# Windowed attention, depthwise convolution, GELU and quantised 3x3 convolutions with batch normalisation

A Trainium2 kernel in Tile, and a series of changes to it. Each change is traced through the code, then its result is given.

The kernel walks over bands of 16 image rows, nine per image, and computes nine attention windows in each band. Beside each window `beside` places steps of other work: layer norms and projections of neighbouring bands, and depthwise convolution steps taken from the list `todo`. Projected rows go to the DRAM buffers `y2_d`, are loaded back in row groups for the convolution, and leave as `cv_d` plus statistics in `st0`. DMAs collected by `store` are issued by `flush`, which `run` calls after each step for the entries that were there before that step. Semaphores follow from the recorded order of accesses to each tile, DRAM tiles included, and the second half of the last image is convolved by `conv_rest` before the batch normalisations and 3x3 convolutions.

## The inputs

The reference program's inputs, by name, type and shape:

~~~text
x: float32 [4, 128, 128, 128]
L0_conv_ln1_g: float32 [128]
L0_conv_ln1_b: float32 [128]
L0_conv_w_qkv: float32 [128, 384]
L0_conv_w_out: float32 [128, 128]
L0_conv_b_out: float32 [128]
L0_conv_ln2_g: float32 [128]
L0_conv_ln2_b: float32 [128]
L0_conv_w_p0: float32 [128, 256]
L0_conv_b_p0: float32 [256]
L0_conv_dw_k: float32 [256, 1, 5, 5]
L0_conv_bn_g: float32 [256]
L0_conv_bn_b: float32 [256]
L0_conv_w_p2: float32 [256, 128]
L0_conv_b_p2: float32 [128]
L1_conv_w1: float32 [128, 128, 3, 3]
L1_conv_w2: float32 [128, 128, 3, 3]
L1_conv_gamma1: float32 [128]
L1_conv_beta1: float32 [128]
L1_conv_gamma2: float32 [128]
L1_conv_beta2: float32 [128]
~~~

## The kernel

This version passes the check below. Parts that the changes do not touch are left out, as marked.

~~~python
from contextlib import ExitStack, nullcontext
import concourse.bass as bass
import concourse.tile as tile
from concourse import bass_isa, mybir
from concourse.masks import make_identity
from concourse._compat import with_exitstack
F32 = mybir.dt.float32
F8 = mybir.dt.float8e4
AF = mybir.ActivationFunctionType
ALU = mybir.AluOpType
AX = mybir.AxisListType
P = 128
HEADS = 4
HD = P // HEADS
RS = 16
STEP = RS - 2
NR = (P - RS) // STEP + 1
NT = RS * RS
RB = 4
LB = 8
NBLK = P // RB
NU2 = NBLK // 2
QW = P + 2
LN_EPS = 1e-5
BN_EPS = 1e-5
ROUND = 12582912.0
N_TAPS = 25
MAX_SCORE = 64.0
GR = 16
CW = P // 2
KD = 2 * (GR + 4)
NCK = 8
NG = P // GR + 1
UW = 4 * NG * CW - CW
MANUAL = {mybir.EngineType.PE, mybir.EngineType.Activation, mybir.EngineType.DVE, mybir.EngineType.SP}
def row_chunks(start, stop, n=RB):
    return [(r, min(n, stop - r)) for r in range(start, stop, n)]
# ... lines 38 to 65 left out
):
    nc = tc.nc
    B = x.shape[0]
    PSUM = bass.MemoryType.PSUM
    tag = "s" if safe else "f"
    const = ctx.enter_context(tc.tile_pool(name=f"const_{tag}", bufs=1))
    dram = ctx.enter_context(
        tc.tile_pool(name=f"dram_{tag}", bufs=1, space=bass.MemoryType.DRAM)
    )
    xf_d = [dram.tile([P, P * P], F32, name=f"xf_d{b}") for b in range(B)]
    y2_d = [dram.tile([2 * GR, 2 * P, NG, CW], F32, name=f"y2_d{b}") for b in range(B - 1)]
    y2_d.append(dram.tile([P + 4, 2, 2 * P, CW], F32, name=f"y2_d{B - 1}"))
    cv_d = [dram.tile([P // GR, 2 * P, GR * P], F32, name=f"cv_d{b}") for b in range(B)]
    dw_d = dram.tile([2 * NCK, KD, 3, 16 * 32], F32, name="dw_d")
    pad_d = dram.tile([2 * GR + 3, 7, 2 * P], F32, name="pad_d")
    band_d = dram.tile([32, 3, KD, 2 * P], F32, name="band_d")
    c1_d = [dram.tile([P, P * P], F32, name=f"c1_d{b}") for b in range(B - 1)]
    id_d = [dram.tile([P, P * P], F32, name=f"id_d{b}") for b in range(B)]
    vectors, used = const.tile([P, 25], F32, name="vectors"), [0]
    def vector(v, name):
        n = v.shape[0] // P
        t = vectors[:, used[0] : used[0] + n]
        used[0] += n
        nc.sync.dma_start(out=t, in_=v.rearrange("(h p) -> p h", p=P))
        return t
    nc.scalar.preload_act_table_set("natural_log_exp_and_others")
    ident = const.tile([P, P], F32, name="ident")
    make_identity(nc, ident)
    ones = const.tile([P, HD], F32, name="ones")
# ... lines 95 to 98 left out
    wqkv = const.tile([P, 3 * P], F32, name="wqkv")
    nc.sync.dma_start(out=wqkv, in_=w_qkv)
    g1, b1 = vector(ln1_g, "g1"), vector(ln1_b, "b1")
    wo = const.tile([P, P], F32, name="wo")
# ... lines 103 to 105 left out
    wp0 = const.tile([P, 2, P], F32, name="wp0")
    nc.sync.dma_start(out=wp0, in_=w_p0.rearrange("p (h m) -> p h m", h=2))
    bp0 = vector(b_p0, "bp0")
    with (
        tc.tile_pool(name=f"prep_{tag}", bufs=1) as prep,
        tc.tile_pool(name=f"ps_p_{tag}", bufs=1, space=PSUM) as ps_p,
    ):
        center = prep.tile([P, P], F32, name="center")
        nc.vector.tensor_scalar(center, ident, -1.0 / P, None, ALU.add)
        nc.vector.tensor_scalar(wqkv[:, :P], wqkv[:, :P], float(HD) ** -0.5, None, ALU.mult)
        pb = ps_p.tile([P, 8], F32, name="pb")
        nc.tensor.matmul(pb[:, 0:1], wqkv[:, :P], b1, start=True, stop=True)
        nc.vector.tensor_copy(qb, pb[:, 0:1])
        bv = prep.tile([P, 1], F32, name="bv")
# ... lines 120 to 128 left out
        for w in (wqkv, wp0.rearrange("p h m -> p (h m)")):
            n = w.shape[1]
            pw = ps_p.tile([P, 3 * P], F32, name="pw")
# ... lines 132 to 137 left out
    stp = sctx.enter_context(tc.tile_pool(name=f"st0_{tag}", bufs=1))
    st0 = stp.tile([P, NCK, 2, 4, len(units), 6], F32, name="st0")
    mvp = stp.tile([P, 2, NCK * 2 * 4], F32, name="mvp")
    def chunk_stats(k):
        flat = st0[:, k].rearrange("p a j n s -> p (a j) (n s)")
        for m in range(8):
            nc.vector.bn_aggr(mvp[:, :, 8 * k + m], flat[:, m, :])
    with ExitStack() as actx:
        pool = lambda name, bufs, **k: actx.enter_context(
            tc.tile_pool(name=f"{name}_{tag}", bufs=bufs, **k)
# ... lines 148 to 156 left out
        pool = lambda name, bufs: bctx.enter_context(tc.tile_pool(name=f"{name}_{tag}", bufs=bufs))
        xp, yp, sums = pool("xp", 2), pool("yp", 2), pool("sums", 1)
        att, attn_t, attn_v = pool("att", 2 if safe else 4), pool("attn_t", 2), pool("attn_v", 2)
        y2t = [[y2p.tile([P, RB, 2, CW], F32, name=f"y2_{h}{n}") for n in range(2)] for h in range(2)]
        stores = []
        xb, xr, yr, qs, kr, ob = {}, {}, {}, {}, {}, {}
        def scratch(n):
            return up.tile([P, UW], F32, name="u")[:, :n]
        def band_matrices():
            held = {}
            def zeros():
                zero = scratch(28 * CW)
                nc.gpsimd.memset(zero, 0.0)
                held["taps"] = taps = scratch(2 * P)[:N_TAPS]
                nc.sync.dma_start(out=taps, in_=dw_k.rearrange("c o i j -> (o i j) c"))
                n = (2 * GR + 3) * 7 * 2 * P // P
                nc.sync.dma_start(
                    out=pad_d.rearrange("y x c -> (y x c)").rearrange("(p n) -> p n", p=P),
                    in_=zero[:, :n],
                )
                held["zero"] = zero
            def edge(b, m, n, g):
                if b == B - 1:
                    d = y2_d[b][P + 2 :] if g else y2_d[b][0:2]
                    out = d.rearrange("r e c x -> (r e c x)").rearrange("(p n x) -> p n x", p=P, x=CW)
                else:
                    out = bass.AP(
                        y2_d[b].tensor, y2_d[b][m, 0, g, 0:1].offset,
                        [[n * NG * CW, P], [NG * CW, n], [1, CW]],
                    )
                nc.sync.dma_start(
                    out=out, in_=held["zero"][:, : n * CW].rearrange("p (n x) -> p n x", x=CW)
                )
            def padded_taps():
                for dy in range(5):
                    nc.sync.dma_start(
                        out=pad_d[GR - 1 + dy, 1:6, :], in_=held["taps"][5 * dy : 5 * dy + 5, :]
                    )
            def by_outputs(ro):
                for eo in range(2):
                    nc.sync.dma_start(
                        out=band_d[2 * ro + eo].rearrange("s (r e) c -> s r (e c)", e=2),
                        in_=bass.AP(
                            pad_d.tensor,
                            pad_d[GR - 1 - ro, 1 - eo, 0:1].offset,
                            [[4 * P, 3], [7 * 2 * P, GR + 4], [1, 4 * P]],
                        ),
                    )
            def load(c, s):
                by_m = scratch(32 * 64)[:KD].rearrange("p (m c) -> p m c", m=32)
                nc.sync.dma_start(
                    out=by_m, in_=band_d[:, s, :, c : c + 64].rearrange("m p c -> p m c")
                )
                held[c, s] = by_m
# ... lines 211 to 224 left out
            def several(*steps):
                def run_all():
                    for s in steps:
                        s()
                return run_all
# ... lines 230 to 243 left out
        def quantised(n, w):
            q = const.tile([P, 9, P], F8, name=f"wq{n}")
            ks = const.tile([P, 1], F32, name=f"kscale{n}")
            wq.append(q)
            kscale.append(ks)
            held = {}
            def load():
                held["w"] = scratch(9 * P)
                nc.sync.dma_start(out=held["w"], in_=w)
            def largest():
                am = small.tile([P, 1], F32, name="am", bufs=2)
                nc.vector.tensor_reduce(am, held["w"], AX.X, ALU.max, apply_absolute_value=True)
                held["row"] = row = rowp.tile([4, 256], F32, name="row")
                store(row[0:1, :P].rearrange("a p -> p a"), am)
            def spread():
                row = held["row"]
                held["am"] = dev.tile([P, 256], F32, name="rstd")[:, :P]
                nc.sync.dma_start(out=held["am"], in_=bass.AP(row.tensor, row.offset, [[0, P], [1, P]]))
            def scales():
                alpha = held["alpha"] = small.tile([P, 1], F32, name="alpha", bufs=2)
                nc.vector.tensor_reduce(alpha, held["am"], AX.X, ALU.max)
                nc.vector.tensor_scalar(alpha, alpha, 1e-12, None, ALU.add)
                nc.vector.tensor_scalar(ks, alpha, 1.0 / 105.0, None, ALU.mult)
                held["ra"] = small.tile([P, 1], F32, name="ra", bufs=2)
                nc.vector.reciprocal(held["ra"], alpha)
            def clip():
                nc.vector.tensor_scalar(held["w"], held["w"], held["ra"], 1.0, ALU.mult, ALU.min)
            def widen():
                nc.vector.tensor_scalar(held["w"], held["w"], -1.0, 7.0, ALU.max, ALU.mult)
            def to_int():
                nc.vector.tensor_scalar(held["w"], held["w"], ROUND, None, ALU.add)
            def to_f8():
                nc.vector.tensor_scalar(
                    q.rearrange("p t o -> p (t o)"), held["w"], ROUND, None, ALU.subtract, saturate=False
                )
            def clip_all():
                scales()
                clip()
            return [load, largest, spread, clip_all, widen, to_int, to_f8]
        def selector(room):
            sel = room[:, : 4 * P].rearrange("p (q m) -> p q m", m=P)
            firsts = ident[:, 0:P:32]
            nc.vector.tensor_copy(
                sel, bass.AP(firsts.tensor, firsts.offset, [firsts.ap[0], firsts.ap[1], [0, P]])
            )
            return sel
        def normalise(src, n, sel=None):
            held = {}
            w = n // 4
            def squares():
                held["sq"] = sq = work.tile([P, LB * P], F32, name="sq")
                nc.scalar.activation(sq[:, :n], src(), AF.Square)
            def variance():
                ps = ps_m.tile([P, 2, 256], F32, name="pm")
# ... lines 298 to 303 left out
                held["rstd"] = rstd = dev.tile([P, 256], F32, name="rstd")
# ... lines 305 to 310 left out
            def deviation():
                rstd = held.pop("rstd")[:, :w]
                nc.scalar.activation(rstd, rstd, AF.Ln, bias=eps_t)
                nc.scalar.activation(rstd, rstd, AF.Exp, scale=-0.5)
                if sel is not None:
                    held["rstd"] = rstd
                    return
                held["row"] = row = rowp.tile([4, 256], F32, name="row")
                nc.scalar.dma_start(out=row[:, :w], in_=rstd[0:P:32, :])
            def spread():
                if sel is not None:
                    rstd = held.pop("rstd")
                    held["all"] = [ps_m.tile([P, 2, n // 4], F32, name="pm") for _ in range(2)]
# ... lines 324 to 327 left out
                    held["xn"] = xnp.tile([P, LB * P], F32, name="xn")
                    return
                row = held.pop("row")
                held["xn"] = xn = xnp.tile([P, LB * P], F32, name="xn")
# ... lines 332 to 335 left out
            def scaled():
                xn = held.pop("xn")
                halves = [xn[:, hh * n // 2 : (hh + 1) * n // 2] for hh in range(2)]
                for hh, t in enumerate(halves):
                    by = held["all"][hh].rearrange("p q w -> p (q w)") if sel is not None else t
                    nc.vector.tensor_tensor(t, by, src()[:, hh * n // 2 : (hh + 1) * n // 2], ALU.mult)
                return halves
            return squares, variance, deviation, spread, scaled
        def store(out, in_):
            stores.append((out, in_))
        def flush(n, engine=nc.sync):
            for out, in_ in stores[:n]:
                engine.dma_start(out=out, in_=in_)
            del stores[:n]
        def product(out, w, v):
            for q in range(4):
                m = slice(32 * q, 32 * q + 32)
                nc.tensor.matmul(out[m], w[:, m], v, start=True, stop=True)
        def rows_of(t, r, n):
            return t[:, r : r + n, :].rearrange("p r c -> p (r c)")
        def windows(a, n):
            a = a[:, : n * P]
            return bass.AP(a.tensor, a.offset, [a.ap[0], [STEP, NR], [P, n], [1, RS]])
        def load_rows(pool, name, t, r, n):
            b, i = bands[t]
            xt = pool.tile([P, LB * P], F32, name=name)
            nc.sync.dma_start(
                out=xt[:, : n * P].rearrange("p (r c) -> p r c", c=P),
                in_=x[b, :, i * STEP + r : i * STEP + r + n, :],
            )
            return xt
        def row_blocks(t):
            return row_chunks(0 if bands[t][1] == 0 else 2, RS, LB)
        def load_ahead(t, n):
            if t + 1 < len(bands):
                nxt = row_blocks(t + 1)[n]
                xb[t + 1, nxt[0]] = load_rows(xp, "xt", t + 1, *nxt)
        def ln1_begin(t):
            b, i = bands[t]
            qs[t] = yp.tile([P, RS, P], F32, name="q")
            if i:
                nc.gpsimd.tensor_copy(rows_of(qs[t], 0, 2), rows_of(qs[t - 1], RS - 2, 2))
            for held, name in ((yr, "yr"), (kr, "kr")):
                held[t] = yp.tile([P, NR, RS, RS], F32, name=name)
# ... lines 380 to 383 left out
        def ln1_chunks(t, sel=None):
            chunks = []
            for at, (r, n) in enumerate(row_blocks(t)):
# ... lines 387 to 398 left out
                def project(m, hh, r=r, n=n // 2, held=held):
                    r = r + hh * n
                    pm = ps_m.tile([P, 512], F32, name="pm")
# ... lines 402 to 413 left out
        def post_begin(t):
            b, i = bands[t]
            rows = RS if i == NR - 1 else STEP
            o = ob[t]
            if i:
                nc.gpsimd.tensor_tensor(o[:, 0:2, :], o[:, 0:2, :], ob[t - 1][:, RS - 2 :, :], ALU.add)
                nc.gpsimd.tensor_scalar(o[:, 0:2, :], o[:, 0:2, :], 0.5, 1.0, ALU.mult, ALU.mult)
            seam = o[:, :rows, STEP : STEP * NR].rearrange("p r (j c) -> p r j c", c=STEP)[:, :, :, 0:2]
            nc.gpsimd.tensor_scalar(seam, seam, 0.5, 1.0, ALU.mult, ALU.mult)
        def finished(t):
            return row_chunks(0, RS if bands[t][1] == NR - 1 else STEP, LB)
        def fetch(t, n):
            xr[t, n] = load_rows(rp, "xr", t, *finished(t)[n])
        def post_chunks(t, sel=None):
            b, i = bands[t]
            chunks = []
            for at, (r, n) in enumerate(finished(t)):
# ... lines 431 to 434 left out
                def project(hh, r=r, n=n, at=at, held=held):
                    if hh == 0:
                        held["xf"] = xfp.tile([P, LB * P], F32, name="xf")
                    px = slice(hh * n // 2 * P, (hh + 1) * n // 2 * P)
                    pm = ps_m.tile([P, 512], F32, name="pm")
# ... lines 440 to 449 left out
                def second(held=held, scaled=scaled):
                    held["xn"] = scaled()
                def p0(h, hh, r=r, n=n // 2, held=held):
                    row = i * STEP + r + hh * n
                    pm = ps_m.tile([P, 512], F32, name="pm")
# ... lines 455 to 484 left out
            return chunks
        def weights(wt, k, jj, n, dma):
            for half in range(2):
                dma(
                    out=wt[64 * half : 64 * half + KD].rearrange("p s c m -> p s (c m)"),
                    in_=dw_d[2 * k + half, :, :, 256 * jj : 256 * (jj + n)],
                )
        def depthwise(outs, wt, ut, n):
            for j in range(n // 4):
                for s, (a, z) in ((1, (0, CW)), (0, (1, CW)), (2, (0, CW - 1))):
                    for half in range(2):
                        hs = slice(64 * half, 64 * half + KD)
                        for q in range(4):
                            c = 4 * j + q
                            nc.tensor.matmul(
                                outs[half][32 * q : 32 * q + 32, j, :, a:z],
                                wt[hs, s, c, :], ut[hs, :, c, a + s - 1 : z + s - 1],
                                start=(s == 1), stop=(s == 2),
                            )
        def input_of(b, g, ng, ch, n, a, z):
            return bass.AP(
                y2_d[b].tensor,
                y2_d[b][GR * g + a, 0, ch, 0:1].offset,
                [[2 * P * CW, 2 * (z - a)], [GR * 2 * 2 * P * CW, ng], [1, n * CW]],
            )
        def conv_steps(n, ahead=2):
            b, g0, ng = units[n]
            nc_ = min(8, 32 // ng)
            tiles = [(k, jj, c) for k in range(NCK) for jj in range(2) for c in range(0, 8, nc_)]
            steps, U, W = [], {}, {}
            nj = nc_ // 4
            def load(at):
                k, jj, c = tiles[at]
                if c == 0:
                    W[k, jj] = up.tile([P, 3, 8, 32], F32, name="w")
                    weights(W[k, jj], k, jj, 1, nc.sync.dma_start)
                if b < B - 1:
                    t = scratch(UW)
                    U[at] = bass.AP(t.tensor, t.offset, [t.ap[0], [CW, ng], [NG * CW, nc_], [1, CW]])
                    for a, z in ((0, GR), (GR, GR + 4)):
                        for half, engine in enumerate((nc.sync, nc.scalar)):
                            src = y2_d[b][0, 32 * k + 16 * half + 8 * jj + c, 0, 0:1].offset
                            engine.dma_start(
                                out=t[64 * half + 2 * a : 64 * half + 2 * z],
                                in_=bass.AP(
                                    y2_d[b].tensor, src + (CW if a else 0),
                                    [[2 * P * NG * CW, 2 * (z - a)], [1, UW]],
                                ),
                            )
                    return
                ut = scratch(ng * nc_ * CW)
                U[at] = ut = ut.rearrange("p (g c x) -> p g c x", g=ng, c=nc_)
                for half in range(2):
                    ch = 32 * k + 16 * half + 8 * jj + c
                    for a, z in ((0, GR), (GR, GR + 4)):
                        nc.sync.dma_start(
                            out=ut[64 * half + 2 * a : 64 * half + 2 * z].rearrange(
                                "p g c x -> p g (c x)"
                            ),
                            in_=input_of(b, g0, ng, ch, nc_, a, z),
                        )
            def products(at):
                k, jj, c0 = tiles[at]
                ut, wt = U.pop(at), W[k, jj]
                if tail:
                    pc = score_banks(at, ng)
                else:
                    pc = [ps_m.tile([P, nj, ng, CW], F32, name="pm") for _ in range(2)]
                depthwise(pc, wt[:, :, c0:], ut, nc_)
                return pc
            def results(at, pc):
                k, jj, c0 = tiles[at]
                for half in range(2):
                    cv = cp.tile([P, nj, ng, CW], F32, name="c")
                    nc.scalar.copy(
                        cv.rearrange("p j g x -> p (j g x)"), pc[half].rearrange("p j g x -> p (j g x)")
                    )
                    for j in range(nj):
                        nc.vector.bn_stats(
                            st0[:, k, half, 2 * jj + c0 // 4 + j, n, :], cv[:, j].rearrange("p g x -> p (g x)")
                        )
                        ch = 32 * k + 16 * half + 8 * jj + c0 + 4 * j
                        store(
                            bass.AP(
                                cv_d[b].tensor,
                                cv_d[b][g0, ch, 0:1].offset,
                                [[CW, P], [2 * P * GR * P, ng], [1, CW]],
                            ),
                            cv[:, j],
                        )
            def begin():
                for at in range(ahead):
                    load(at)
            steps.append(begin)
            for at in range(len(tiles)):
                def one(at=at):
                    if at + ahead < len(tiles):
                        load(at + ahead)
                    while pending:
                        pending.pop(0)()
                    pc = products(at)
                    if tail:
                        pending.append(lambda: results(at, pc))
                    else:
                        results(at, pc)
                steps.append(one)
            return steps
        def score_banks(at, ng):
            sc = ps_s.tile([P, 2, 2, NT], F32, name=f"sc{at % 2}")
            return [
                sc[:, half].rearrange("p a n -> p (a n)").rearrange("p (j g x) -> p j g x", g=ng, x=CW)
                for half in range(2)
            ]
        def conv_rest(n, pool):
            b, g0, ng = units[n]
            tiles = [(k, jj) for k in range(NCK) for jj in range(2)]
            ahead = 6
            U, W = {}, {}
            def load(at, a, z, g, m):
                k, jj = tiles[at]
                for half, engine in enumerate((nc.sync, nc.gpsimd)):
                    engine.dma_start(
                        out=U[at][64 * half + 2 * a : 64 * half + 2 * z, g : g + m].rearrange(
                            "p g c x -> p g (c x)"
                        ),
                        in_=input_of(b, g0 + g, m, 32 * k + 16 * half + 8 * jj, 8, a, z),
                    )
            def begin(at):
                U[at] = pool.tile([P, ng, 8, CW], F32, name="ur", bufs=ahead)
                W[at] = pool.tile([P, 3, 8, 32], F32, name="wr", bufs=ahead)
                weights(W[at], *tiles[at], 1, nc.gpsimd.dma_start)
            for at in range(ahead):
                begin(at)
                load(at, 0, GR, 0, ng - 1)
                load(at, GR, GR + 4, 0, ng - 2)
            def step(at):
                k, jj = tiles[at]
                pc = score_banks(at, ng)
                depthwise(pc, W[at], U[at], 8)
                for half in range(2):
                    cv = cp.tile([P, 2, ng, CW], F32, name="c")
                    nc.scalar.copy(
                        cv.rearrange("p j g x -> p (j g x)"), pc[half].rearrange("p j g x -> p (j g x)")
                    )
                    for j in range(2):
                        nc.vector.bn_stats(
                            st0[:, k, half, 2 * jj + j, n, :], cv[:, j].rearrange("p g x -> p (g x)")
                        )
                        (nc.sync, nc.scalar)[half].dma_start(
                            out=bass.AP(
                                cv_d[b].tensor,
                                cv_d[b][g0, 32 * k + 16 * half + 8 * jj + 4 * j, 0:1].offset,
                                [[CW, P], [2 * P * GR * P, ng], [1, CW]],
                            ),
                            in_=cv[:, j],
                        )
            def run_all():
                for at in range(ahead):
                    load(at, 0, GR, ng - 1, 1)
                    load(at, GR, GR + 4, ng - 2, 2)
                for at in range(len(tiles)):
                    step(at)
                    if at % 2:
                        chunk_stats(at // 2)
                    if at + ahead < len(tiles):
                        begin(at + ahead)
                        load(at + ahead, 0, GR, 0, ng)
                        load(at + ahead, GR, GR + 4, 0, ng)
            return run_all
        def attention(t):
            b, i = bands[t]
            S = {}
            def begin():
                ob[t] = op.tile([P, RS, P], F32, name="ob")
            def queries(j, hs, r=0, n=RS):
                return qs[t][hs, r : r + n, j * STEP : j * STEP + RS]
            def region(src, j):
                return src[t][:, j].rearrange("p r c -> p (r c)")
            def values_in(j):
                two = range(j, min(j + 2, NR))
                pv = ps_m.tile([P, 2, 2, P], F32, name="pm")
# ... lines 666 to 670 left out
                v = attn_v.tile([P, 2, 2, P], F32, name="v")
# ... lines 672 to 674 left out
            def scores(j):
                sc = [ps_s.tile([P, 2, 2, NT], F32, name=f"sc{p}") for p in range(2)]
# ... lines 677 to 685 left out
                for p in range(2):
                    pt = att.tile([P, 2, 2, NT], F32, name="pt")
                    nc.scalar.activation(pt, sc[p], AF.Exp)
                    S["pt", j].append(pt)
            def halves(j):
                S["sm", j] = []
                for p in range(2):
                    sm = sums.tile([P, 2, NT], F32, name=f"sm{p}")
                    pt = S["pt", j][p]
                    add = nc.vector.tensor_tensor if p else nc.gpsimd.tensor_tensor
                    add(sm, pt[:, :, 0, :], pt[:, :, 1, :], ALU.add)
                    S["sm", j].append(sm)
            def scores_safe(j):
                S["pt", j] = [att.tile([P, 2, 2, NT], F32, name="pt") for p in range(2)]
                qt = attn_t.tile([P, NT], F32, name="rd")
# ... lines 701 to 703 left out
                for h in range(HEADS):
                    hs = slice(h * HD, (h + 1) * HD)
                    sc = ps_s.tile([P, 2, 2, NT], F32, name=f"sc{h % 2}")
# ... lines 707 to 712 left out
                    nmax = small.tile([P, 2], F32, name="nmax")
                    nc.vector.tensor_reduce(nmax, sc[:, 0], AX.X, ALU.max, negate=True)
                    pr = attn_t.tile([P, 2, NT], F32, name="pr")
                    den = small.tile([P, 2], F32, name="den")
# ... lines 717 to 732 left out
            def values(j):
                pt, v = S.pop(("pt", j)), S.pop(("v", j))
                po = ps_o.tile([P, 2, NT], F32, name="po")
# ... lines 736 to 751 left out
                part = attn_t.tile([P, RS, 2], F32, name="part")
# ... lines 753 to 756 left out
                else:
                    rd = sums.tile([P, NT], F32, name="rd")
# ... lines 759 to 763 left out
                if j:
                    seam = o[:, :, j * STEP : j * STEP + 2]
                    nc.gpsimd.tensor_tensor(seam, seam, part, ALU.add)
            begin()
            if safe:
                return scores_safe, lambda j: None, values_in, values
            return scores, halves, values_in, values
        def beside(t, sel=None):
            one = list(early) if t else ln1_chunks(1)
            early[:] = ln1_chunks(t + 2) if t + 2 < T else []
            two = post_chunks(t - 1, sel) if t else []
            had = len(todo)
            if t >= 2:
                b, i = bands[t - 2]
                if i == NR - 1 and b < B - 1:
                    todo.extend(conv_steps(b))
                    share[0] = NR if b < B - 2 else 5
                elif b == B - 1 and i == 4:
                    todo.extend(conv_steps(B - 1))
                    share[0] = 7
            fresh = len(todo) > had
            n = len(todo) // share[0] if fresh else -(-len(todo) // max(share[0], 1))
            conv = [todo.pop(0) for _ in range(n if t < T else 0)]
            share[0] -= 1
            a1, a2 = one if one else ([None] * 9,) * 2
            b1, b2 = two if two else ([None] * 11,) * 2
            if t == T:
                more = lambda n: [todo.pop(0) for _ in range(min(n, len(todo)))]
                return [
                    *more(2), *b1[:2], *b2[:2], b1[2], *more(1), b1[3], b2[2], *more(1), b2[3], b1[4], b2[4],
                    *more(1), b1[5], b2[5], *more(1), b1[6], *b1[7:], b2[6], *more(1), *b2[7:], *more(len(todo)),
                ]
            c = [[] for _ in range(NR)]
            order = (1, 5, 7, 3, 8, 4, 6, 2, 0) if fresh else (1, 5, 3, 7, 8, 4, 6, 2, 0)
            for j in sorted(order[: len(conv)]):
                c[j] = [conv.pop(0)]
            x1 = lambda: fetch(t, 0)
            x2 = lambda: fetch(t, 1)
            f, left[:] = list(left), b2[7:]
            s1 = early[0][0] if early else None
            plan = [
                ([a1[1]], [], f, [*c[0], a1[2]]),
                ([], [a1[3], *c[1]], [], [a2[0]]),
                ([a2[1]], [a1[4]], b1[:2], [*c[2], a2[2]]),
                ([], [a2[3], *c[3]], [], [b1[2]]),
                ([b1[3]], [a2[4]], [*a1[5:], *b2[:2]], [*c[4], b1[4]]),
                ([], [b1[5], *c[5]], [], [b2[2]]),
                ([b2[3]], [b1[6]], a2[5:], [*c[6], b2[4]]),
                ([], [b2[5], x1, *c[7]], [], []),
                ([], [b2[6], x2], b1[7:], [*c[8], s1]),
            ]
            if t == 0:
                plan[0] = ([], [], [], [*c[0], *a1[:3]])
            if t <= NR:
                left[:] = [*b1[9:], *b2[7:]]
                full = (f[:3], f[3:], b1[:2], b2[:2], a1[5:7], a1[7:], a2[5:7], a2[7:], b1[7:9])
                plan = [(one, two, w, four) for (one, two, three, four), w in zip(plan, full)]
            return plan
        def run(steps):
            for s in steps:
                if s:
                    n = len(stores)
                    s()
                    flush(n)
        T = len(bands)
        todo, share, left, early, tail, pending = [], [0], [], [], [], []
        wq, kscale = [], []
        one, two = quantised(0, w1), quantised(1, w2)
        for n in range(len(one) + 1):
            todo += one[n : n + 1] + two[max(n - 1, 0) : n]
        todo += band_matrices()
        share[0] = NR + 1
        for blk in row_blocks(0):
            xb[0, blk[0]] = load_rows(xp, "xt", 0, *blk)
        bng, bnb = vector(bn_g, "bng"), vector(bn_b, "bnb")
        wp2 = const.tile([P, 2, P], F32, name="wp2")
        nc.sync.dma_start(out=wp2, in_=w_p2.rearrange("(h p) m -> p h m", p=P))
        bp2 = vector(b_p2, "bp2")
        ga1, be1 = vector(gamma1, "ga1"), vector(beta1, "be1")
        ga2, be2 = vector(gamma2, "ga2"), vector(beta2, "be2")
        with nullcontext() if safe else tc.manual_schedule(engines=MANUAL):
# ... lines 845 to 849 left out
            for t in range(T):
# ... lines 851 to 854 left out
                for j, side in enumerate(beside(t)):
                    scores(j)
                    if last:
                        last()
                    run(side[0])
                    halves(j)
                    if j == 0 and t:
                        post_begin(t - 1)
                    run(side[1])
                    if j % 2 == 0:
                        values_in(j)
                    run(side[2])
                    run(side[3])
                    last = lambda j=j, values=values: values(j)
            last()
            flush(len(stores))
            post_begin(T - 1)
            bctx.close()
            late = actx.enter_context(tc.tile_pool(name=f"late_{tag}", bufs=1))
            tail.append(True)
            run(left)
            left.clear()
            flush(len(stores))
            rest = conv_rest(len(units) - 1, late)
            run(beside(T, selector(late.tile([P, 4 * P], F32, name="sel"))))
            run(pending)
            flush(len(stores))
            rest()
    def affine(mean, var, n, gamma, beta, name):
        rs = const.tile([P, n], F32, name=f"rs{name}")
        nc.vector.tensor_scalar(rs, var, BN_EPS, None, ALU.add)
        nc.gpsimd.tensor_tensor(rs, rs, mhalf[:, :n], ALU.pow)
        scale = const.tile([P, n], F32, name=f"scale{name}")
        nc.vector.tensor_tensor(scale, rs, gamma, ALU.mult)
        shift = const.tile([P, n], F32, name=f"shift{name}")
        nc.vector.tensor_tensor(shift, mean, scale, ALU.mult)
        nc.vector.tensor_tensor(shift, beta, shift, ALU.subtract)
        return scale, shift
    def batchnorm(st, gamma, beta, ks, times, name):
        mv = const.tile([P, 2], F32, name=f"mv{name}")
        ks2 = const.tile([P, 1], F32, name=f"ks2{name}")
        gk = const.tile([P, 2], F32, name=f"gk{name}")
        bt = const.tile([P, 1], F32, name=f"bt{name}")
        at = B * NBLK - 8
        def before():
            nc.vector.tensor_tensor(ks2, ks, ks, ALU.mult)
            for n, sign in enumerate((1.0, -1.0)):
                nc.vector.tensor_scalar(gk[:, n : n + 1], gamma, ks, sign * times, ALU.mult, ALU.mult)
            nc.vector.tensor_scalar(bt, beta, times, None, ALU.mult)
        def most():
            nc.vector.bn_aggr(mv, st[:, :at, :].rearrange("p c s -> p (c s)"))
            half = at * RB * P / 2.0
            for n in range(2):
                e = st[:, at - 1, 3 * n : 3 * n + 3]
                nc.vector.memset(e[:, 0:1], half)
                nc.vector.tensor_copy(e[:, 1:2], mv[:, 0:1])
                nc.vector.tensor_scalar(e[:, 2:3], mv[:, 1:2], half, None, ALU.mult)
        def rest():
            nc.vector.bn_aggr(mv, st[:, at - 1 :, :].rearrange("p c s -> p (c s)"))
            rs = const.tile([P, 1], F32, name=f"rs{name}")
            nc.vector.tensor_scalar(rs, mv[:, 1:2], ks2, BN_EPS, ALU.mult, ALU.add)
            nc.gpsimd.tensor_tensor(rs, rs, mhalf[:, :1], ALU.pow)
            scale = const.tile([P, 2], F32, name=f"scale{name}")
            nc.vector.tensor_scalar(scale, gk, rs, None, ALU.mult)
            shift = const.tile([P, 1], F32, name=f"shift{name}")
            nc.vector.scalar_tensor_tensor(
                shift, mv[:, 0:1], scale[:, 1:2], bt, ALU.mult, ALU.add
            )
            return scale[:, 0:1], shift
        return before, most, rest
    mv0 = const.tile([P, 2, 2], F32, name="mv0")
    with (
        nullcontext() if safe else tc.manual_schedule(engines=MANUAL),
        tc.tile_pool(name=f"bn0_{tag}", bufs=1) as bn0,
        tc.tile_pool(name=f"ps_q_{tag}", bufs=1, space=PSUM) as ps_q,
    ):
        nk = NCK * 2 * 4
        mv = mvp
        sq = bn0.tile([P, nk], F32, name="sqp")
        nc.vector.tensor_tensor(sq, mv[:, 0, :], mv[:, 0, :], ALU.mult)
        nc.vector.tensor_tensor(mv[:, 1, :], mv[:, 1, :], sq, ALU.add)
        all1 = bn0.tile([P, 1], F32, name="all1")
        nc.vector.memset(all1, 1.0 / 32)
        pq = ps_q.tile([P, 2, 2], F32, name="pq")
        ex = bn0.tile([P, 2, nk, 4], F32, name="ex")
# ... lines 940 to 954 left out
        sq0 = bn0.tile([P, 2], F32, name="sq0")
# ... lines 956 to 959 left out
    if not safe:
        with (
            tc.tile_pool(name="prep2", bufs=1) as prep,
            tc.tile_pool(name="ps_p2", bufs=1, space=PSUM) as ps_p,
        ):
            sq = prep.tile([P, 2 * P], F32, name="sq")
            nc.vector.tensor_tensor(sq, wqkv[:, : 2 * P], wqkv[:, : 2 * P], ALU.mult)
            all1 = prep.tile([P, P], F32, name="all1")
            nc.vector.memset(all1, 1.0)
            pn = ps_p.tile([P, 2 * P], F32, name="pn")
            nc.tensor.matmul(pn, all1, sq, start=True, stop=True)
            norm = prep.tile([P, 2 * HEADS], F32, name="norm")
# ... lines 972 to 974 left out
            mask = prep.tile([P, HEADS], F32, name="mask")
# ... lines 976 to 978 left out
            qb2 = prep.tile([P, 1], F32, name="qb2")
            nc.vector.tensor_tensor(qb2, qb, qb, ALU.mult)
            nc.vector.tensor_scalar(mask, mask, qb2, None, ALU.mult)
            pq = ps_p.tile([P, HEADS], F32, name="pq")
            nc.tensor.matmul(pq, all1, mask, start=True, stop=True)
            bound = prep.tile([P, HEADS], F32, name="bound")
# ... lines 985 to 987 left out
            top = prep.tile([P, 1], F32, name="top")
# ... lines 989 to 992 left out
    st1 = const.tile([P, B * NBLK, 6], F32, name="st1")
    st2 = const.tile([P, B * NBLK, 6], F32, name="st2")
    q1p = ctx.enter_context(tc.tile_pool(name="q1p", bufs=1))
    def padded(pool, name):
        q = pool.tile([P, QW, QW], F8, name=name)
        nc.gpsimd.memset(q[:, 0, :], 0.0)
        nc.gpsimd.memset(q[:, QW - 1, :], 0.0)
        nc.gpsimd.memset(q[:, 1 : QW - 1, 0:1], 0.0)
        nc.gpsimd.memset(q[:, 1 : QW - 1, QW - 1 :], 0.0)
        return q
    U = 2 * RB * P
    units = [(b, k) for b in range(B) for k in range(NU2)]
    def pixels(k):
        return slice(k * U, (k + 1) * U)
    def rows_in(q, k):
        return q[:, 1 + 2 * RB * k : 1 + 2 * RB * (k + 1), 1 : 1 + P]
    def conv3x3(pool, n, w):
        b, k = units[n]
        pc = pool.tile([P, 2, RB, P], F32, name="pc")
# ... lines 1012 to 1019 left out
        return pc.rearrange("p h r c -> p h (r c)")
    def stats_of(st, n, pc):
        for h in range(2):
            nc.vector.bn_stats(st[:, 2 * n + h, :], pc[:, h])
    def to_int(q, a):
        nc.vector.tensor_scalar(
            q, a.rearrange("p (r c) -> p r c", c=P), ROUND, None, ALU.subtract, saturate=False
        )
    c1_s = q1p.tile([P, P * P], F32, name="c1_s")
# ... lines 1029 to 1031 left out
    def gelu_stage():
        with (
            tc.tile_pool(name="ld", bufs=3) as ld,
            tc.tile_pool(name="bw", bufs=2) as bw,
            tc.tile_pool(name="ps_b", bufs=2, space=PSUM) as ps_b,
            tc.tile_pool(name="ps_c", bufs=2, space=PSUM) as ps_c,
        ):
            loaded, stores = {}, []
            def load(n):
                b, k = units[n]
                cv = ld.tile([P, 2, U], F32, name="cv")
                nc.sync.dma_start(
                    out=cv,
                    in_=cv_d[b][k // 2].rearrange("(h p) n -> p h n", p=P)[:, :, pixels(k % 2)],
                )
                loaded[n] = [cv]
            def load_xf(n):
                b, k = units[n]
                xf = ld.tile([P, U], F32, name="xfl")
                nc.sync.dma_start(out=xf, in_=xf_d[b][:, pixels(k)])
                loaded[n].append(xf)
            def gelus(n):
                for px in (slice(0, U // 2), slice(U // 2, U)) if n == 0 else (slice(0, U),):
                    cv = loaded[n][0][:, :, px]
                    for h in range(2):
                        nc.scalar.activation(
                            cv[:, h], cv[:, h], AF.Gelu, bias=sh0[:, h : h + 1], scale=sc0[:, h : h + 1]
                        )
                    nc.scalar.activation(cv, cv, AF.Gelu)
            def second_projection(n):
                b, k = units[n]
                cv, xf = loaded.pop(n)
                pb = ps_b.tile([P, 2, RB * P], F32, name="pb")
                for m in range(2):
# ... lines 1066 to 1070 left out
                y = bw.tile([P, U], F32, name="y")
# ... lines 1072 to 1077 left out
                a = bw.tile([P, U], F32, name="a")
# ... lines 1079 to 1081 left out
            def quantise(n, a):
                b, k = units[n]
                nc.vector.tensor_scalar(a, a, 15.0, ROUND, ALU.mult, ALU.add)
                to_int(rows_in(q1[b], k), a)
            def keep(n, pc):
                b, k = units[n]
                c = c1_s[:, pixels(k)] if b == B - 1 else bw.tile([P, U], F32, name="c1")
                nc.scalar.copy(c, pc.rearrange("p h n -> p (h n)"))
                if b < B - 1:
                    stores.append((c1_d[b][:, pixels(k)], c))
# ... lines 1092 to 1119 left out
    def last_stages():
        with (
            tc.tile_pool(name="fp", bufs=3) as fp,
            tc.tile_pool(name="zp", bufs=4) as zp,
            tc.tile_pool(name="idp", bufs=8) as idp,
            tc.tile_pool(name="ps_d", bufs=4, space=PSUM) as ps_d,
        ):
# ... lines 1127 to 1131 left out
            def load_first(n):
                b, k = units[n]
                if b == B - 1:
                    firsts[n] = c1_s[:, pixels(k)]
                else:
                    firsts[n] = fp.tile([P, U], F32, name="c1l")
                    nc.sync.dma_start(out=firsts[n], in_=c1_d[b][:, pixels(k)])
            def load_id(at):
                b, k = units[order[at]]
                idt[at] = idp.tile([P, U], F32, name="idt")
                nc.sync.dma_start(out=idt[at], in_=id_d[b][:, pixels(k)])
# ... lines 1143 to 1172 left out
            for at, n in enumerate(order):
                b, k = units[n]
                pc = conv3x3(ps_d, n, wq[1]).rearrange("p h n -> p (h n)") if b < B - 1 else c1_s[:, pixels(k)]
                z = zp.tile([P, U], F32, name="z")
# ... lines 1177 to 1186 left out
def conv_seq_kernel(tc: tile.TileContext, *args: bass.AP):
    nc = tc.nc
    with tc.tile_pool(name="flag", bufs=1) as fp:
        flag = fp.tile([1, 1], mybir.dt.int32, name="flag")
        layers(tc, False, flag, *args)
        large = nc.values_load(flag[0:1, 0:1])
        with tc.If(large > 0):
            layers(tc, True, flag, *args)
_INS = [
# ... lines 1196 to 1200 left out
def kernel(**inputs):
# ... lines 1202 to 1208 left out
    for name in _INS:
# ... lines 1210 to 1215 left out
        args.append(nc.dram_tensor(f"in_{name}_dram", a.shape, _mybir.dt.from_np(a.dtype), kind="ExternalInput").ap())
    args.append(nc.dram_tensor("out_0_dram", tuple(inputs["x"].shape), _mybir.dt.float32, kind="ExternalOutput").ap())
# ... lines 1218 to 1222 left out
~~~

## The check

Each version is built for the chip and then run in the instruction-level simulator with its race detector on. The run must end, and the outputs must be finite and agree with the reference within bounds. A version can fail by a data race (a PSUM bank conflict among them), a semaphore race, a deadlock, NaN or inf, wrong values, a read of memory that it has not written, or a refusal by the build. The simulator fills memory that was never written with NaN and refuses most reads of bytes that still belong to an earlier tile. Tile gives a tile its slot at its first write; tiles of one tag take their slots in the order in which the code first writes them, while other ready work may be reordered; a deadlock over slots is found when the kernel is built.

## Change 1, to the kernel above

~~~diff
--- before.py
+++ after.py
@@ -184,7 +184,7 @@
                         y2_d[b].tensor, y2_d[b][m, 0, g, 0:1].offset,
                         [[n * NG * CW, P], [NG * CW, n], [1, CW]],
                     )
-                nc.sync.dma_start(
+                nc.gpsimd.dma_start(
                     out=out, in_=held["zero"][:, : n * CW].rearrange("p (n x) -> p n x", x=CW)
                 )
             def padded_taps():
@@ -546,14 +546,8 @@
             def products(at):
                 k, jj, c0 = tiles[at]
                 ut, wt = U.pop(at), W[k, jj]
-                if tail:
-                    pc = score_banks(at, ng)
-                else:
-                    pc = [ps_m.tile([P, nj, ng, CW], F32, name="pm") for _ in range(2)]
+                pc = [ps_m.tile([P, nj, ng, CW], F32, name="pm") for _ in range(2)]
                 depthwise(pc, wt[:, :, c0:], ut, nc_)
-                return pc
-            def results(at, pc):
-                k, jj, c0 = tiles[at]
                 for half in range(2):
                     cv = cp.tile([P, nj, ng, CW], F32, name="c")
                     nc.scalar.copy(
@@ -580,13 +574,7 @@
                 def one(at=at):
                     if at + ahead < len(tiles):
                         load(at + ahead)
-                    while pending:
-                        pending.pop(0)()
-                    pc = products(at)
-                    if tail:
-                        pending.append(lambda: results(at, pc))
-                    else:
-                        results(at, pc)
+                    products(at)
                 steps.append(one)
             return steps
         def score_banks(at, ng):
@@ -622,7 +610,7 @@
                 pc = score_banks(at, ng)
                 depthwise(pc, W[at], U[at], 8)
                 for half in range(2):
-                    cv = cp.tile([P, 2, ng, CW], F32, name="c")
+                    cv = pool.tile([P, 2, ng, CW], F32, name="cr", bufs=8)
                     nc.scalar.copy(
                         cv.rearrange("p j g x -> p (j g x)"), pc[half].rearrange("p j g x -> p (j g x)")
                     )
@@ -777,21 +765,21 @@
                 b, i = bands[t - 2]
                 if i == NR - 1 and b < B - 1:
                     todo.extend(conv_steps(b))
-                    share[0] = NR if b < B - 2 else 5
+                    share[0] = NR
                 elif b == B - 1 and i == 4:
                     todo.extend(conv_steps(B - 1))
-                    share[0] = 7
             fresh = len(todo) > had
             n = len(todo) // share[0] if fresh else -(-len(todo) // max(share[0], 1))
-            conv = [todo.pop(0) for _ in range(n if t < T else 0)]
+            if T > t > T - NR:
+                n = -(-(len(todo) + (17 if t < T - 3 else 0)) // (T - t))
+            conv = [todo.pop(0) for _ in range(n)]
             share[0] -= 1
             a1, a2 = one if one else ([None] * 9,) * 2
             b1, b2 = two if two else ([None] * 11,) * 2
             if t == T:
-                more = lambda n: [todo.pop(0) for _ in range(min(n, len(todo)))]
                 return [
-                    *more(2), *b1[:2], *b2[:2], b1[2], *more(1), b1[3], b2[2], *more(1), b2[3], b1[4], b2[4],
-                    *more(1), b1[5], b2[5], *more(1), b1[6], *b1[7:], b2[6], *more(1), *b2[7:], *more(len(todo)),
+                    *b1[:2], *b2[:2], b1[2], b1[3], b2[2], b2[3], b1[4], b2[4],
+                    b1[5], b2[5], b1[6], *b1[7:], b2[6], *b2[7:],
                 ]
             c = [[] for _ in range(NR)]
             order = (1, 5, 7, 3, 8, 4, 6, 2, 0) if fresh else (1, 5, 3, 7, 8, 4, 6, 2, 0)
@@ -826,7 +814,7 @@
                     s()
                     flush(n)
         T = len(bands)
-        todo, share, left, early, tail, pending = [], [0], [], [], [], []
+        todo, share, left, early = [], [0], [], []
         wq, kscale = [], []
         one, two = quantised(0, w1), quantised(1, w2)
         for n in range(len(one) + 1):
@@ -871,13 +859,12 @@
             post_begin(T - 1)
             bctx.close()
             late = actx.enter_context(tc.tile_pool(name=f"late_{tag}", bufs=1))
-            tail.append(True)
+            assert not todo
             run(left)
             left.clear()
             flush(len(stores))
             rest = conv_rest(len(units) - 1, late)
             run(beside(T, selector(late.tile([P, 4 * P], F32, name="sel"))))
-            run(pending)
             flush(len(stores))
             rest()
     def affine(mean, var, n, gamma, beta, name):
~~~

The edit issues `edge`'s zero stores from `nc.gpsimd`, drops the `tail`/`pending` path, makes `beside` spread all of `todo` before band `T`, and gives `conv_rest` its own `cr` tiles. Two things are to be checked: whether each band's quota fits the nine places of `order` and `todo` is empty at the assert, and whether the zero stores read `held["zero"]` before its `u` slot is reused.

A unit with `b < B - 1` has `ng` = 8: four channels of eight groups end exactly at `UW` = 2240. That gives `nc_` = 4, 32 tiles and, with `begin`, 33 steps. The last image's units have `ng` = 4, so 16 tiles and 17 steps. Each image before `B - 2` drains over nine bands as 3, 4, 4, 4, 4, 4, 4, 3, 3, so band `T - 8` starts with 33. The new quota pops 7, 7, 6, 6, 6, receives 17 at `T - 3`, and pops 6, 6, 6. No quota exceeds nine, so `order` places every step, and 33 + 17 - 50 leaves `todo` empty at the assert.

`held["zero"]` is filled by `nc.gpsimd.memset` and read by the DMA in `edge`, which counts as an accessor whichever queue issues it. The release of a `u` slot depends on all accessors, and the order of `scratch` calls is untouched. The next tile in that slot is therefore written only after the zero stores have finished.

`cr` has eight slots for two tiles a step, each freed by its own `bn_stats` and DMA.

Verdict: it passes the check.

Result: the version passed the check.

## Change 2, to the kernel above

~~~diff
--- before.py
+++ after.py
@@ -788,10 +788,9 @@
             a1, a2 = one if one else ([None] * 9,) * 2
             b1, b2 = two if two else ([None] * 11,) * 2
             if t == T:
-                more = lambda n: [todo.pop(0) for _ in range(min(n, len(todo)))]
                 return [
-                    *more(2), *b1[:2], *b2[:2], b1[2], *more(1), b1[3], b2[2], *more(1), b2[3], b1[4], b2[4],
-                    *more(1), b1[5], b2[5], *more(1), b1[6], *b1[7:], b2[6], *more(1), *b2[7:], *more(len(todo)),
+                    *b1[:2], *b2[:2], b1[2], b1[3], b2[2], b2[3], b1[4], b2[4],
+                    b1[5], b2[5], b1[6], *b1[7:], b2[6], *b2[7:],
                 ]
             c = [[] for _ in range(NR)]
             order = (1, 5, 7, 3, 8, 4, 6, 2, 0) if fresh else (1, 5, 3, 7, 8, 4, 6, 2, 0)
~~~

The edit removes `more` from `beside`, so the list returned for `t == T` holds only the steps of `b1` and `b2` and takes none from `todo`. Two things are to be checked: whether every convolution step in `todo` has run before `st0` and `cv_d` are read, and whether the remaining order of `b1` and `b2` steps writes the `y2_d` rows that `rest` loads.

`conv_steps(b)` for image `B - 2` brings 33 steps at band `T - 8` with `share[0]` = 5, and they drain as 6, 7, 7, 7, 6. At `T - 3`, `conv_steps(B - 1)` brings 17 steps, `begin` and 16 tiles, with `share[0] = 7`. The quotas are 17 // 7 = 2, then 3, then 3, so 9 steps remain when `beside(T)` is called. There `conv` takes none and the returned list takes none. Only `begin` and tiles 0 to 6 have run; tile 7, which is `k` = 3 and `jj` = 1, and every tile of `k` 4 to 7 have not.

The `b1` and `b2` steps keep their relative order, and the `flush(len(stores))` after them issues the last rows, so the `y2_d` loads in `rest` are served.

`rest` then calls `chunk_stats(3)` after its step 7. Its `bn_aggr` reads `flat[:, 2, :]`, all units of `st0` for `k` = 3, half 0, index 2, and the six values of unit `B - 1` there were never written. The matching `cv_d` channels are missing too, but `gelu_stage` reads those later.

Verdict: it reads memory that it has not written, or goes out of bounds.

Result: the version read memory that it had not written, or went out of bounds.

~~~text
RuntimeError: Attempt to read data for sbuf tensor st0_143 (id: 15) accessed memory that's partially uninitialized
~~~

## Change 3, on top of change 1

~~~diff
--- before.py
+++ after.py
@@ -75,7 +75,8 @@
     xf_d = [dram.tile([P, P * P], F32, name=f"xf_d{b}") for b in range(B)]
     y2_d = [dram.tile([2 * GR, 2 * P, NG, CW], F32, name=f"y2_d{b}") for b in range(B - 1)]
     y2_d.append(dram.tile([P + 4, 2, 2 * P, CW], F32, name=f"y2_d{B - 1}"))
-    cv_d = [dram.tile([P // GR, 2 * P, GR * P], F32, name=f"cv_d{b}") for b in range(B)]
+    cv_d = [dram.tile([P // GR, 2 * P, GR * P], F32, name=f"cv_d{b}") for b in range(B - 1)]
+    cv_d.append(dram.tile([2, 2 * P // 4, P // GR // 2, 4, GR * P], F32, name=f"cv_d{B - 1}"))
     dw_d = dram.tile([2 * NCK, KD, 3, 16 * 32], F32, name="dw_d")
     pad_d = dram.tile([2 * GR + 3, 7, 2 * P], F32, name="pad_d")
     band_d = dram.tile([32, 3, KD, 2 * P], F32, name="band_d")
@@ -507,6 +508,15 @@
                 y2_d[b][GR * g + a, 0, ch, 0:1].offset,
                 [[2 * P * CW, 2 * (z - a)], [GR * 2 * 2 * P * CW, ng], [1, n * CW]],
             )
+        def result_of(b, g0, ng, ch, nj):
+            if b < B - 1:
+                return bass.AP(
+                    cv_d[b].tensor, cv_d[b][g0, ch, 0:1].offset, [[CW, P], [2 * P * GR * P, ng], [1, CW]]
+                )
+            return bass.AP(
+                cv_d[b].tensor, cv_d[b][g0 // ng, ch // 4, 0, 0, 0:1].offset,
+                [[CW, P], [4 * GR * P, nj * ng], [1, CW]],
+            )
         def conv_steps(n, ahead=2):
             b, g0, ng = units[n]
             nc_ = min(8, 32 // ng)
@@ -557,15 +567,7 @@
                         nc.vector.bn_stats(
                             st0[:, k, half, 2 * jj + c0 // 4 + j, n, :], cv[:, j].rearrange("p g x -> p (g x)")
                         )
-                        ch = 32 * k + 16 * half + 8 * jj + c0 + 4 * j
-                        store(
-                            bass.AP(
-                                cv_d[b].tensor,
-                                cv_d[b][g0, ch, 0:1].offset,
-                                [[CW, P], [2 * P * GR * P, ng], [1, CW]],
-                            ),
-                            cv[:, j],
-                        )
+                    store(result_of(b, g0, ng, 32 * k + 16 * half + 8 * jj + c0, nj), cv.rearrange("p j g x -> p (j g) x"))
             def begin():
                 for at in range(ahead):
                     load(at)
@@ -618,14 +620,10 @@
                         nc.vector.bn_stats(
                             st0[:, k, half, 2 * jj + j, n, :], cv[:, j].rearrange("p g x -> p (g x)")
                         )
-                        (nc.sync, nc.scalar)[half].dma_start(
-                            out=bass.AP(
-                                cv_d[b].tensor,
-                                cv_d[b][g0, 32 * k + 16 * half + 8 * jj + 4 * j, 0:1].offset,
-                                [[CW, P], [2 * P * GR * P, ng], [1, CW]],
-                            ),
-                            in_=cv[:, j],
-                        )
+                    (nc.sync, nc.scalar)[half].dma_start(
+                        out=result_of(b, g0, ng, 32 * k + 16 * half + 8 * jj, 2),
+                        in_=cv.rearrange("p j g x -> p (j g) x"),
+                    )
             def run_all():
                 for at in range(ahead):
                     load(at, 0, GR, ng - 1, 1)
@@ -1027,10 +1025,16 @@
             def load(n):
                 b, k = units[n]
                 cv = ld.tile([P, 2, U], F32, name="cv")
-                nc.sync.dma_start(
-                    out=cv,
-                    in_=cv_d[b][k // 2].rearrange("(h p) n -> p h n", p=P)[:, :, pixels(k % 2)],
-                )
+                if b < B - 1:
+                    nc.sync.dma_start(
+                        out=cv,
+                        in_=cv_d[b][k // 2].rearrange("(h p) n -> p h n", p=P)[:, :, pixels(k % 2)],
+                    )
+                for h in range(2 if b == B - 1 else 0):
+                    nc.sync.dma_start(
+                        out=cv[:, h],
+                        in_=cv_d[b][k // 8, 32 * h : 32 * h + 32, k // 2 % 4, :, pixels(k % 2)],
+                    )
                 loaded[n] = [cv]
             def load_xf(n):
                 b, k = units[n]
~~~

The edit gives the last image's `cv_d` a five-dimensional layout, writes each `cv` tile with one DMA through `result_of`, and loads that image per channel half in `gelu_stage`. Two things are to be checked: whether `result_of` and `load` assign each channel, row group and pixel the same address, and whether the `[32, 4, U]` source slice is a legal DMA partner for `cv[:, h]`.

For earlier images `nj` is 1, so the first branch of `result_of` is the old pattern and covers the whole `cv` tile. For the last image `ng` is 4 and `nj` is 2. In `[2, 64, 4, 4, 2048]` one channel steps 2048, one row group 8192 and one channel quad 32768. `result_of` steps partitions by `CW` = 64, so partition 32q + r lands at 2048q + 64r, inside channel q of the quad. Its middle dimension steps 8192 over 8 entries in the order `(j g)`; from `j` = 0 to 1 that is 4 × 8192 = 32768, the next quad. `load` reads row group `k // 2` as half `k // 8` and group `k // 2 % 4`, and quads 32h to 32h + 31 as channels 128h to 128h + 127. Writer and reader name the same addresses.

The slice is `[32, 4, 1024]` with steps 32768, 2048 and 1, listing channel 4Q + c in order: 131072 elements, as in `[128, 1024]`. The blocking is on the DRAM side, while `cv[:, h]` steps one partition in dim 0. The Trainium skill's page "DMA: Bandwidth & Descriptors" takes the engine count from each side's slowest dimension; 16 divides both 32 and 128, so every engine moves 8192 elements on both sides.

Verdict: it passes the check.

Result: the version passed the check.

## Change 4, on top of change 1

~~~diff
--- before.py
+++ after.py
@@ -865,7 +865,6 @@
             flush(len(stores))
             rest = conv_rest(len(units) - 1, late)
             run(beside(T, selector(late.tile([P, 4 * P], F32, name="sel"))))
-            flush(len(stores))
             rest()
     def affine(mean, var, n, gamma, beta, name):
         rs = const.tile([P, n], F32, name=f"rs{name}")
~~~

The edit removes the `flush(len(stores))` between `run(beside(T, ...))` and `rest()`. Two things are to be checked: whether every entry that the last step of that `run` appends to `stores` is still issued as a DMA, and whether all rows of `y2_d[B - 1]` that the loads in `rest` read have been written by then.

`run` records `n = len(stores)` before a step and calls `flush(n)` after it, so what a step appends is issued only after the following step. The list for `t == T` ends in `*b2[7:]`, and its last step has no follower. `rest` is `run_all`, which issues its DMAs directly through `load`, `weights` and `step` and never calls `flush`. The last step's entries are still in `stores` while `rest` issues every load.

`b2` is the second chunk of band `T - 1`, with `i` = 8 and `r` = 8. Its closing `p0`, with `hh` = 1, has `row` = 112 + 8 + 4 = 124, so it covers image rows 124 to 127 of one 128-channel half. Two zero rows come first in `y2_d[B - 1]`, which makes them rows 126 to 129 there. For group 7, the load from 0 to `GR` covers rows 112 to 127, and the 16 tiles together read all 256 channels.

Rows 126 and 127 of that half are thus loaded without having been written. The simulator holds NaN there, and the load reads it from `y2_d[B - 1]`.

Verdict: it produces NaN or inf.

Result: the version produced NaN or inf.

~~~text
NonfiniteError: y2_d3_71 has 2048 nan elements, 3.125%
~~~
